# A change to a kernel

A Trainium2 kernel in raw Bass. Each change is traced through the code before it is run; then its result is given, and at the end why.

## The kernel

This version passes the check below. Parts that the changes do not touch are left out, as marked.

~~~python
import concourse.bass as bass
from concourse import mybir
from contextlib import ExitStack
F32 = mybir.dt.float32
BF16 = mybir.dt.bfloat16
I32 = mybir.dt.int32
ALU = mybir.AluOpType
ACT = mybir.ActivationFunctionType
AX = mybir.AxisListType
BATCH, SEQ, D = 2, 1024, 128
TOKENS = BATCH * SEQ
P = 128
TILES = TOKENS // P
BANK = 512
# ... lines 15 to 21 left out
def wait(eng, sem, value):
    if not isinstance(value, int) or value > 0:
        eng.wait_ge(sem, value)
# ... lines 25 to 34 left out
class Kernel:
    def __init__(self, nc, ctx):
        self.nc, self.ctx, self.stage = nc, ctx, 0
        self.x = self.sb("residual", [P, TILES, D])
        self.ident = self.sb("ident", [P, P])
# ... lines 40 to 44 left out
    def sb(self, name, shape, dt=F32, ctx=None):
        return (ctx or self.ctx).enter_context(self.nc.sbuf_tensor(name, shape, dt))
    def ps(self, name, shape, dt=F32, ctx=None):
        return (ctx or self.ctx).enter_context(self.nc.psum_tensor(name, shape, dt))
    def sem(self, name):
        if self.stage_sems is None:
            return self.ctx.enter_context(self.nc.semaphore(name))
        self.stage_sems.append(self.nc.alloc_semaphore(name=name))
# ... lines 53 to 61 left out
    def __init__(self, k, tag, ctx, xn=None):
# ... lines 63 to 69 left out
        self.xn = xn if xn is not None else k.sb(f"xn{tag}", [P, TILES, D], ctx=ctx)
# ... lines 71 to 101 left out
        self.scale = k.sb(f"q_scale{tag}", [P, 2, self.nb], ctx=ctx)
# ... lines 103 to 125 left out
def prepare(k, x_in, w_gate, w_up, w_down):
    nc = k.nc
    with ExitStack() as ctx:
# ... lines 129 to 133 left out
        s_x, s_w, s_zero = k.sem("s_x"), k.sem("s_w"), k.sem("s_zero")
        s_dve, s_y, s_round, s_wq, s_tp = (k.sem(n) for n in ("s_wdve", "s_wy", "s_wround", "s_wq", "s_wtp"))
        k.s_x = s_x
        with nc.Block() as block:
# ... lines 138 to 147 left out
            def _(pool):
                nc.gpsimd.memset(k.ident[:, :], 0.0).then_inc(k.s_ident, 1)
                pool.wait_ge(k.s_ident, 1)
                nc.gpsimd.affine_select(out=k.ident[:, :], in_=k.ident[:, :], compare_op=ALU.not_equal, fill=1.0,
                                        base=0, pattern=[[-1, P]], channel_multiplier=1).then_inc(k.s_ident, 1)
# ... lines 153 to 183 left out
def fp4_ffn(k, tag):
# ... lines 185 to 189 left out
    with ExitStack() as ctx:
        W2 = 2 * FF
        ln = Norm(k, tag, ctx)
# ... lines 193 to 326 left out
def store(k, out):
    nc = k.nc
    s_out = k.sem("s_out")
# ... lines 330 to 334 left out
HEADS = 16
DH = D // HEADS
# ... lines 337 to 341 left out
def transposed_norm(k, tag, xnT, xn=None):
    nc = k.nc
    with ExitStack() as ctx:
        ln = Norm(k, tag, ctx, xn)
# ... lines 346 to 367 left out
def delta_constants(k, ctx):
# ... lines 369 to 371 left out
    k.ones = k.sb("ones", [P, P], ctx=ctx)
    k.pick = k.sb("pick", [P, DH, P], ctx=ctx)
    k.place = k.sb("place", [P, DH, P], ctx=ctx)
    s_m, s_v = k.sem("s_mask"), k.sem("s_maskv")
    with nc.Block() as block:
        @block.gpsimd
        def _(pool):
# ... lines 379 to 382 left out
            nc.gpsimd.affine_select(out=m3(k.same_head), in_=m3(k.ones), compare_op=ALU.is_ge, fill=0.0, base=0,
                                    pattern=[[-DH, HEADS], [0, DH]], channel_multiplier=1).then_inc(s_m, 1)
            pool.wait_ge(s_m, 3)
            nc.gpsimd.affine_select(out=m3(k.same_head), in_=m3(k.same_head), compare_op=ALU.is_ge, fill=0.0,
                                    base=DH - 1, pattern=[[DH, HEADS], [0, DH]], channel_multiplier=-1).then_inc(s_m, 1)
# ... lines 388 to 398 left out
def delta_attention(k, w, tag="_d"):
    nc = k.nc
    v3 = lambda ap: ap.rearrange("p (n t) -> p n t", t=CHUNK)
    with ExitStack() as ctx:
# ... lines 403 to 410 left out
        s_w = k.sem("s_dw")
        with ExitStack() as inner:
            xnT = k.sb("xnT_d", [P, TOKENS], ctx=inner)
# ... lines 414 to 441 left out
def delta_inputs(k, ctx, xnT, wT, gT, gwide, bias, taps, qT, kT, decay, nab, bv):
# ... lines 443 to 445 left out
    NB = TOKENS // BANK
    with ExitStack() as inner:
# ... lines 448 to 462 left out
        with nc.Block() as block:
# ... lines 464 to 504 left out
            def _(act):
# ... lines 506 to 511 left out
                for n in range(3 * BATCH):
                    m, b = n // BATCH, n % BATCH
                    act.wait_ge(s_cv, n + 1)
                    dst = act_out[:, m, b * SEQ:(b + 1) * SEQ]
# ... lines 516 to 527 left out
            def _(dve):
                ch = Chain(dve, s_dve)
                dve.wait_ge(s_pad, 1)
                for n in range(3 * BATCH):
                    m, b = n // BATCH, n % BATCH
                    dve.wait_ge(s_sil, (n + 1) * (SEQ // BANK))
                    dst = conv[:, m, b, :]
# ... lines 535 to 549 left out
                for n in range(NN):
                    m, c = n // NB, n % NB
                    dve.wait_ge(s_back, n + 1)
                    at = slice(c * BANK, (c + 1) * BANK)
                    nc.vector.tensor_tensor((qT, kT)[m][:, at], act_out[:, m, at], ps2[:, n % 4, :],
                                            ALU.mult).then_inc(s_fin, 1)
def delta_keys(k, kT, hist):
    nc = k.nc
    NB = TOKENS // BANK
    PERB = BANK // CHUNK
# ... lines 560 to 587 left out
def delta_scan(k, hist, decay, nab, bv, v3):
    nc = k.nc
    WIDE = NC * DH
    with ExitStack() as ctx:
# ... lines 592 to 602 left out
        def at(ap, t):
# ... lines 604 to 606 left out
        with nc.Block() as block:
# ... lines 608 to 627 left out
            def _(dve):
                dve.wait_ge(s_init, 2)
                for t in range(CHUNK):
                    key = hist[:, 0, t, :]
# ... lines 632 to 734 left out
def delta_out(k, hist, z, v3, oT, woT, bo):
    nc = k.nc
    NB = TOKENS // BANK
    PERB = BANK // CHUNK
    PER_TILE = BANK // P
    with ExitStack() as ctx:
        ps = k.ps("out_ps", [P, NB, BANK], ctx=ctx)
        s_weighed, s_ready, s_o, s_copied, s_y = (k.sem(n) for n in ("s_weighed", "s_ready", "s_o", "s_ocopied", "s_y"))
        rows = hist[:, :, :, :].rearrange("p k t (n e) -> p k n t e", e=DH)
        with nc.Block() as block:
# ... lines 745 to 772 left out
            def _(dve):
                for c in range(NB):
                    at = slice(c * PERB, (c + 1) * PERB)
# ... lines 776 to 793 left out
SLOTS = TILES + EXPERTS
class Moe:
# ... lines 796 to 801 left out
        self.before = k.sb("m_before", [P, P], ctx=ctx)
        self.ones = k.sb("m_ones", [P, P], ctx=ctx)
# ... lines 804 to 806 left out
        self.s_w, self.s_c = k.sem("s_mw"), k.sem("s_mc")
        self.LOADS = 7
    def load(self, k, w):
        nc = k.nc
        with nc.Block() as block:
# ... lines 812 to 822 left out
            def _(pool):
                nc.gpsimd.memset(self.ones[:, :], 1.0).then_inc(self.s_c, 1)
                pool.wait_ge(self.s_c, 1)
                nc.gpsimd.affine_select(out=self.before[:, :], in_=self.ones[:, :], compare_op=ALU.is_gt, fill=0.0,
                                        base=0, pattern=[[1, P]], channel_multiplier=-1)
# ... lines 828 to 830 left out
def moe_ffn(k, moe, rows_dram, result_dram, tag):
    nc = k.nc
    with ExitStack() as ctx:
        where = k.sb(f"where{tag}", [P, TILES], I32, ctx=ctx)
        which = k.sb(f"which{tag}", [P, SLOTS], I32, ctx=ctx)
        s_scattered = k.sem(f"s_scattered{tag}")
        with ExitStack() as inner:
            xn = k.sb(f"xn{tag}", [P, TILES, D], ctx=inner)
            xnT = k.sb(f"xnT{tag}", [P, TOKENS], ctx=inner)
# ... lines 840 to 844 left out
def moe_route(k, moe, xn, xnT, xs, where, which, tag):
    nc = k.nc
    TE = [P, TILES, EXPERTS]
    with ExitStack() as ctx:
# ... lines 849 to 851 left out
        top, score, first = f("top", [P, TILES]), f("score", [P, TILES]), f("first", [P, TILES])
# ... lines 853 to 858 left out
        spot, owner, owner2 = f("spot", [P, TILES]), f("owner", [P, SLOTS]), f("owner2", [P, SLOTS])
        te = lambda ps: ps[:, 0:TILES * EXPERTS].rearrange("p (t e) -> p t e", e=EXPERTS)
        s_lg, s_top, s_sc, s_hot, s_cnt, s_dve = (k.sem(f"{n}{tag}") for n in ("s_lg", "s_top", "s_sc", "s_hot", "s_cnt", "s_rdve"))
        with nc.Block() as block:
            @block.tensor
            def _(pe):
                pe.wait_ge(moe.s_w, moe.LOADS * 16)
# ... lines 866 to 872 left out
                nc.tensor.matmul(counts[:, 1, 0:TILES * EXPERTS], moe.ones[:, :], hot, start=True, stop=True).then_inc(s_cnt, 1)
# ... lines 874 to 878 left out
            def _(dve):
# ... lines 880 to 882 left out
                nc.vector.tensor_reduce(top[:, :], te(logits), AX.X, ALU.max).then_inc(s_top, 1)
# ... lines 884 to 887 left out
                nc.vector.tensor_tensor(onehot[:, :, :], ordered[:, :, :], wide(first[:, :], TE), ALU.is_equal).then_inc(s_hot, 1)
# ... lines 889 to 893 left out
                for step in (1, 2, 4, 8):
                    src, dst = upto[a], upto[1 - a]
# ... lines 896 to 904 left out
                for n, step in enumerate((1, 2, 4)):
                    src, dst = tiles[n], tiles[n + 1]
# ... lines 907 to 920 left out
def moe_shared(k, moe, xnT, xs, where, rows_dram, s_scattered, tag):
    nc = k.nc
    NB = TOKENS // BANK
    with ExitStack() as ctx:
# ... lines 925 to 929 left out
        with nc.Block() as block:
# ... lines 931 to 938 left out
            def _(pe):
# ... lines 940 to 949 left out
                for c in range(NB):
                    for half in range(HALVES):
                        if c >= 1:
                            pe.wait_ge(s_h, HALVES * (c - 1) + half + 1)
                        for m in range(2):
                            ins = nc.tensor.matmul(gu[:, half, m, :], moe.shared_gu[:, m, half * P:(half + 1) * P],
                                                   xnT[:, c * BANK:(c + 1) * BANK], start=True, stop=True)
# ... lines 957 to 979 left out
def moe_routed(k, moe, where, which, rows_dram, result_dram, tag):
# ... lines 981 to 983 left out
    with ExitStack() as ctx:
        rows = k.sb(f"rows{tag}", [P, SLOTS, D], ctx=ctx)
# ... lines 986 to 995 left out
        names = ("s_rowsall", "s_tx", "s_xT", "s_rgu", "s_rsilu", "s_rh", "s_th", "s_hT", "s_ry", "s_rres", "s_stored", "s_backall")
        s_rows, s_tx, s_xT, s_gu, s_silu, s_h, s_th, s_hT, s_y, s_res, s_stored, s_back = (k.sem(f"{n}{tag}") for n in names)
# ... lines 998 to 1000 left out
        with nc.Block() as block:
            @block.sync
            def _(sp):
                for n in range(LOADS):
                    sp.dma_start(rows[:, n * PART:(n + 1) * PART, :], tiled(rows_dram)[:, n * PART:(n + 1) * PART, :]).then_inc(s_rows[n], 16)
# ... lines 1006 to 1009 left out
            def _(pe):
                def to_columns(j):
                    pe.wait_ge(s_rows[j // PART], 16)
                    if j >= 2:
                        pe.wait_ge(s_xT, j - 1)
                    nc.tensor.transpose(tpx[:, j % 2, 0:P], rows[:, j, :], k.ident[:, :]).then_inc(s_tx, 1)
                def gate_up(j):
                    pe.wait_ge(s_xT, j + 1)
# ... lines 1018 to 1021 left out
                def turn_h(j):
# ... lines 1023 to 1025 left out
                    for t in range(HALVES):
                        ins = nc.tensor.transpose(tph[:, j % 2, t * P:(t + 1) * P], h[:, j % 2, t * P:(t + 1) * P], k.ident[:, :])
# ... lines 1028 to 1053 left out
            def _(act):
                def columns(j):
# ... lines 1056 to 1058 left out
                    nc.scalar.copy(rowsT[:, j % 2, :], tpx[:, j % 2, 0:P]).then_inc(s_xT, 1)
# ... lines 1060 to 1099 left out
def clear_rows(k, rows_dram):
    nc = k.nc
    s_z, s_c = k.sem("s_zeroed"), k.sem("s_cleared")
    with ExitStack() as ctx:
        zero = k.sb("zero", [P, D], ctx=ctx)
        with nc.Block() as block:
            @block.vector
            def _(dve):
                nc.vector.memset(zero[:, :], 0.0).then_inc(s_z, 1)
            @block.sync
            def _(sp):
                sp.wait_ge(s_z, 1)
                sp.dma_start(rows_dram.rearrange("(s p) c -> p s c", p=P),
                             zero[:, :].unsqueeze(1).to_broadcast([P, SLOTS, D])).then_inc(s_c, 16)
# ... lines 1114 to 1150 stand in the diff
        if u >= 0:
            order.append((0, u))
        while m < maxima_due(u):
            order.append((1, m))
            m += 1
    place = {x: n for n, x in enumerate(order)}
    return {x: (n % SLOTS_ST, order[n - SLOTS_ST] if n >= SLOTS_ST else None) for x, n in place.items()}
def causal_attention(k, w, parts_dram, tag="_c"):
    nc = k.nc
    NB = TOKENS // BANK
    NQK = 2 * NB
    RING = 4
    ring = ring_table()
    with ExitStack() as ctx:
        QA = k.sb("QA", [P, HEADS, SEQ], BF16, ctx=ctx)
        KA = k.sb("KA", [P, HEADS, SEQ], BF16, ctx=ctx)
        V = k.sb("V", [P, BATCH, QT, HEADS, DH + 1], ctx=ctx)
        wqkv = k.sb("c_wqkv", [P, 3 * D], ctx=ctx)
# ... lines 1169 to 1171 left out
        zb = k.sb("c_zb", [P, P], BF16, ctx=ctx)
        shifted = k.sb("c_shifted", [P, 6, P], BF16, ctx=ctx)
        idm = k.sb("c_idm", [P, 2, P], BF16, ctx=ctx)
        future = k.sb("c_future", [P, 2, P], BF16, ctx=ctx)
        sel = k.sb("c_sel", [P, DH, HEADS, DH], ctx=ctx)
# ... lines 1177 to 1186 stand in the diff
        OT = k.sb("OT", [P, 2, BANK], ctx=ctx)
        YT = k.sb("YT", [P, BATCH, SEQ], ctx=ctx)
        den = k.sb("c_den", [P, 2 * P], ctx=ctx)
        rec = k.sb("c_rec", [P, 2 * P], ctx=ctx)
# ... lines 1191 to 1199 stand in the diff
         s_y) = (
            k.sem(n) for n in ("s_mx", "s_nm", "s_neg", "s_split", "s_ms", "s_tm", "s_tme", "s_row", "s_st", "s_pt",
                               "s_mk", "s_av", "s_ot", "s_den", "s_crec", "s_bc", "s_yn", "s_cy"))
        s_yt = [k.sem("s_yt0"), k.sem("s_yt1")]
        NOUT = 8
        def slot_of(x):
            return bank[:, 2 * ring[x][0]:2 * ring[x][0] + 2, :]
        def free_slot(eng, x):
# ... lines 1208 to 1217 stand in the diff
                sp.dma_start(wqkv[:, :], w["wqkv"]).then_inc(s_w, 16)
                for m in range(2):
                    sp.dma_start(bias[:, m:m + 1], w["bqkv"][m * D:(m + 1) * D].rearrange("(p a) -> p a", a=1)).then_inc(s_w, 16)
                sp.dma_start(wide[:, 0, :], w["bqkv"][2 * D:].rearrange("(a n) -> a n", a=1).to_broadcast([P, D])).then_inc(s_w, 16)
                sp.dma_start(wide[:, 1, :], w["bproj"].rearrange("(a n) -> a n", a=1).to_broadcast([P, D])).then_inc(s_w, 16)
                sp.dma_start(wp[:, :], w["wproj"]).then_inc(s_w, 16)
# ... lines 1224 to 1242 stand in the diff
                        o = HALFP * b + MAXROW
                        sp.dma_start(QA[o:o + PARTS, h, :], nrows[b * PARTS * QT:(b + 1) * PARTS * QT, :]).then_inc(s_row, 16)
                def send_out(h):
                    sp.wait_ge(s_ot, h + 1)
                    for par in range(2):
                        for b in range(BATCH):
                            g = 2 * par + b
                            dst = YT[h * DH:(h + 1) * DH, b, :].rearrange("p (n two c) -> p two n c", two=2, c=P)[:, par]
                            sp.dma_start(dst, OT[32 * g:32 * g + DH, h % 2, :].rearrange("p (n c) -> p n c", c=P)).then_inc(s_yt[h % 2], 16)
                            sp.dma_start(den[h * DH + 2 * g:h * DH + 2 * g + 2, :], OT[32 * g + DH:32 * g + DH + 1, h % 2, :]
                                         ).then_inc(s_yt[h % 2], 16)
                rows = outs = 0
# ... lines 1255 to 1260 stand in the diff
                        outs += 1
# ... lines 1262 to 1269 stand in the diff
                pool.wait_ge(s_set, 5)
                for n, base in enumerate((0, HALFP, -HALFP)):
                    nc.gpsimd.affine_select(out=shifted[:, n, :], in_=zb[:, :], compare_op=ALU.not_equal, fill=1.0, base=base,
                                            pattern=[[-1, P]], channel_multiplier=1).then_inc(s_set, 1)
                    nc.gpsimd.affine_select(out=shifted[:, 3 + n, :], in_=zb[:, :], compare_op=ALU.is_ge, fill=MASKED, base=base,
                                            pattern=[[-1, P]], channel_multiplier=1).then_inc(s_set, 1)
                pool.wait_ge(s_set, 11)
                for n, t in enumerate((idm, future)):
                    for half, s, shift in ((0, 0, 0), (0, 1, 1), (1, 0, 2), (1, 1, 0)):
                        at = slice(HALFP * half, HALFP * (half + 1))
                        nc.gpsimd.tensor_copy(t[at, s, :], shifted[at, 3 * n + shift, :]).then_inc(s_set, 1)
                pool.wait_ge(s_set, 19)
# ... lines 1282 to 1291 stand in the diff
                                        ALU.add).then_inc(s_bias, 1)
# ... lines 1293 to 1314 stand in the diff
                        split(rows)
                        rows += 1
                    if u >= 0:
                        causal(u)
            @block.vector
            def _(dve):
                ln.on_vector_stats(Chain(dve, s_ldve))
                ln.on_vector_apply(dve)
                def low(n):
                    dve.wait_ge(s_mid, n + 1)
                    nc.vector.tensor_tensor(parts[:, n % RING, 2, :], rest[:, n % RING, :], parts[:, n % RING, 1, :],
                                            ALU.subtract).then_inc(s_lo, 1)
                for n in range(NQK):
                    m = n % 2
                    dve.wait_ge(s_hi, n + 1)
                    if n >= RING:
                        dve.wait_ge(s_lo, n - RING + 1)
                    nc.vector.scalar_tensor_tensor(rest[:, n % RING, :], bank[:, 4 + n % RING, :], bias[:, m:m + 1],
                                                   parts[:, n % RING, 0, :], ALU.add, ALU.subtract).then_inc(s_rest, 1)
                    if n >= 1:
                        low(n - 1)
                low(NQK - 1)
                dve.wait_ge(s_set, 4)
                for g in range(4):
                    dve.wait_ge(s_v, g + 1)
                    b, j0 = g * 4 // QT, g * 4 % QT
# ... lines 1341 to 1357 stand in the diff
                for b in range(BATCH):
                    for par in range(2):
                        g = 2 * par + b
                        dve.wait_ge(s_bc, 2 * b + par + 1)
                        y = YT[:, b, :].rearrange("p (n two c) -> p two n c", two=2, c=P)[:, par]
                        nc.vector.tensor_tensor(y, y, bank[:, g, :].rearrange("p (n c) -> p n c", c=P), ALU.mult).then_inc(s_yn, 1)
                dve.wait_ge(s_bias, 1)
                for g in range(4):
                    dve.wait_ge(s_y, g + 1)
                    xr = k.x[:, 4 * g:4 * g + 4, :].rearrange("p t c -> p (t c)")
                    nc.vector.tensor_tensor(xr, xr, bank[:, 4 + g, :], ALU.add)
            @block.scalar
            def _(act):
                def columns(c):
                    act.wait_ge(s_t, c + 1)
                    nc.scalar.copy(xnT[:, c * BANK:(c + 1) * BANK], bank[:, c, :]).then_inc(s_xT, 1)
                def middle(n):
                    act.wait_ge(s_rest, n + 1)
                    nc.scalar.copy(parts[:, n % RING, 1, :], rest[:, n % RING, :]).then_inc(s_mid, 1)
                act.wait_ge(s_w, 6 * 16)
                columns(0)
                for n in range(NQK):
                    m, r = n % 2, n % RING
                    if m == 0 and n // 2 + 1 < NB:
                        columns(n // 2 + 1)
                    act.wait_ge(s_qk, n + 1)
                    wait(act, s_out[r], 16 * (n // RING))
                    nc.scalar.activation(parts[:, r, 0, :], bank[:, 4 + r, :], ACT.Identity, bias=bias[:, m:m + 1]).then_inc(s_hi, 1)
                    if n >= 1:
                        middle(n - 1)
                middle(NQK - 1)
                act.preload_act_table(ACT.Exp)
                def rows_out(h):
                    act.wait_ge(s_tm, h + 1)
# ... lines 1392 to 1410 stand in the diff
                    while outs < outs_due(u):
                        copy_out(outs)
                        outs += 1
            @block.tensor
            def _(pe):
# ... lines 1416 to 1422 stand in the diff
                    for m in range(2):
                        n = 2 * c + m
                        wait(pe, s_rest, n - RING + 1)
                        nc.tensor.matmul(bank[:, 4 + n % RING, :], wqkv[:, m * D:(m + 1) * D], xnT[:, c * BANK:(c + 1) * BANK],
                                         start=True, stop=True).then_inc(s_qk, 1)
                pe.wait_ge(s_w, 6 * 16)
                turn_tiles(0)
                for c in range(NB):
                    if c + 1 < NB:
# ... lines 1432 to 1438 stand in the diff
                pe.wait_ge(s_vcopy, 4)
                pe.wait_ge(s_rest, NQK)
                pe.wait_ge(s_set, 19)
# ... lines 1442 to 1462 stand in the diff
                    wait(pe, s_tme, h)
# ... lines 1464 to 1493 stand in the diff
                    if u >= 0:
                        score_item(u)
                    while maxima < maxima_due(u):
                        max_item(maxima)
                        maxima += 1
                    while rows < rows_due(u):
                        max_to_rows(rows)
                        rows += 1
                    while values < values_due(u):
# ... lines 1503 to 1505 left out
                for b in range(BATCH):
                    for par in range(2):
                        g = 2 * par + b
                        for half in range(2):
                            ins = nc.tensor.matmul(bank[:, g, half * 2 * P:(half + 1) * 2 * P], sel[:, 2 * g + half].rearrange("p h d -> p (h d)"),
                                                   rec[:, :], start=True, stop=True)
                        ins.then_inc(s_bc, 1)
                pe.wait_ge(s_ot, HEADS)
# ... lines 1514 to 1520 stand in the diff
def build_program(nc, a, out):
    with ExitStack() as ctx:
# ... lines 1523 to 1529 stand in the diff
            clear_rows(k, rows_dram)
            k.in_stage(fp4_ffn, "_f1")
            k.in_stage(delta_attention, a)
            k.in_stage(fp4_ffn, "_f2")
        moe = Moe(k, ctx)
        moe.load(k, a)
        k.in_stage(moe_ffn, moe, rows_dram, result_dram, "_m1")
        k.in_stage(causal_attention, a, parts_dram)
        k.in_stage(moe_ffn, moe, rows_dram, result_dram, "_m2")
        store(k, out)
def kernel(**inputs):
# ... lines 1541 to 1543 left out
    d0 = {n[len("L0_attn_"):]: np.asarray(v) for n, v in inputs.items() if n.startswith("L0_attn_")}
# ... lines 1545 to 1558 left out
    arrays = {n: np.ascontiguousarray(v) for n, v in arrays.items()}
    nc = bacc.Bacc("TRN2", target_bir_lowering=False, num_devices=1)
    aps = {n: nc.dram_tensor(f"in_{n}", v.shape, mybir.dt.from_np(v.dtype), kind="ExternalInput").ap()
           for n, v in arrays.items()}
    out = nc.dram_tensor("out", (BATCH, SEQ, D), F32, kind="ExternalOutput").ap()
    build_program(nc, aps, out)
    r = run_bass_kernel_spmd(nc, [{f"in_{n}": v for n, v in arrays.items()}], core_ids=[0])
    return r.results[0]["out"]
~~~

## The check

Each version is built for the chip and then run in the instruction-level simulator with its race detector on. The run must end, and the outputs must be finite and agree with the reference within bounds. A version can fail by a data race, a semaphore race, a deadlock, NaN or inf, wrong values, a read of memory that it has not written, or a refusal by the build. The simulator fills memory that was never written with NaN and refuses most reads of bytes that still belong to an earlier tile. The race detector takes semaphore waits and drains, with what follows from them, as order. Queue order serves between TensorE's matmuls and transposes, except in the row-tile case below; on another engine it does not order a compute instruction's write after an earlier compute instruction's read, whatever the distance. It also counts as data races, when nothing orders them, two engines on one PSUM bank and 32-partition quadrant, reads included; two matmuls from different row tiles of one tiling mode into one bank and quadrant; and two Pool instructions in which different Q7 cores both read or both write the same 16 partitions, the cores being counted from each operand's start partition. A wait on an engine's compute instruction covers its earlier compute instructions. Most reads of SBUF or PSUM bytes last written under another tensor's name are refused, padding included.

## Change 1, to the kernel above

~~~diff
--- before.py
+++ after.py
@@ -1114,37 +1114,57 @@
                 sp.wait_ge(s_c, 16)
 QT = SEQ // P
 PARTS = 3
-KPART = (0, 1, 2, 0, 1, 0)
-QPART = (0, 0, 0, 1, 1, 2)
-MAXROW = len(QPART) * DH
+COPIES = (((0, 0, 3), (3, 0, 2), (5, 0, 1)), ((3, 0, 3), (0, 1, 2), (1, 0, 1), (2, 0, 1)))
+PRODUCTS = 6
+MAXROW = PRODUCTS * DH
 HALFP = P // BATCH
 SCALE = float(DH) ** -0.5
-TWO_ONES = 1.0 + 0x3F80 / 2.0 ** 23
 MASKED = -1e30
-PIECES = [(j, par) for j in range(QT) for par in range(2) if (j + 1 - par) // 2 < QT // 2]
-MAXIMA = [(i, lo, min(lo + BANK, (i + 1) * P)) for i in range(QT) for lo in range(0, (i + 1) * P, BANK)]
-NST, NMX = len(PIECES), len(MAXIMA)
-ALONE = BANK // P
+BIG = 3e38
+HALFQ = QT // 2
+PLACE = [i if i < HALFQ else QT + HALFQ - 1 - i for i in range(QT)]
+def queries_of(j, par):
+    spots = sorted(PLACE[i] // 2 for i in range(j, QT) if PLACE[i] % 2 == par)
+    return spots[0], len(spots)
+ITEMS = [[(0, 0)], [(0, 1)], [(1, 0), (6, 0)], [(1, 1)], [(2, 0), (7, 0)], [(2, 1), (5, 1)], [(3, 0), (4, 0)], [(3, 1), (6, 1)],
+         [(5, 0), (4, 1)]]
+VALUES = [(0, 1), (2, 3), (4, 5), (6, 7), (8,)]
+def runs_of(i):
+    return [(i, x) for x in list(range(min(i + 1, HALFQ))) + (list(range(PLACE[i], QT)) if i >= HALFQ else [])]
+BLOCKS = [x for p in range(HALFQ) for x in runs_of(p) + runs_of(QT - 1 - p)]
+NST, NMX = len(ITEMS), len(BLOCKS) // HALFQ
 AHEAD = NMX + 5
 SETTLE = 3
 BEHIND = 2
+MASKS = [[k for k, (j, par) in enumerate(item) if PLACE[j] % 2 == par] for item in ITEMS]
+NMASK = sum(map(bool, MASKS))
 SLOTS_ST = 3
 PRING = 6
-GROUPS = ((0, 1), (1, 2), (2, 4), (4, 8), (8, 16))
-def first_block(j, par):
-    return (j + 1 - par) // 2
+GROUPS = ((0, 1), (1, 2), (2, 4), (4, 8), (8, 12), (12, 16))
+EARLY = 3
+def pieces_of(u):
+    at, out = 0, []
+    for j, par in ITEMS[u % NST]:
+        f, n = queries_of(j, par)
+        out.append((j, par, f, at, n * P))
+        at += n * P
+    return u // NST, out
+def masks_through(u):
+    return u // NST * NMASK + sum(map(bool, MASKS[:u % NST + 1]))
+def group_with(u):
+    return u // NST * len(VALUES) + next(g for g, items in enumerate(VALUES) if u % NST in items)
 def maxima_due(u):
-    return min(HEADS * NMX, AHEAD + (u + 1) * NMX // NST)
+    return min(HEADS * NMX, AHEAD + u + 1)
 ENDED = min(u for u in range(HEADS * NST) if maxima_due(u) == HEADS * NMX)
 def rows_due(u):
     return HEADS if u >= ENDED + SETTLE else max(0, (maxima_due(u) - SETTLE) // NMX)
 def values_due(u):
     if u >= HEADS * NST - 1:
-        return HEADS * QT
+        return HEADS * len(VALUES)
     done = max(0, u + 1 - BEHIND)
-    return done // NST * QT + sum((j, 1) in PIECES[:done % NST] for j in range(QT))
+    return done // NST * len(VALUES) + sum(items[-1] < done % NST for items in VALUES)
 def outs_due(u):
-    return values_due(u - 1) // QT
+    return values_due(u - 1) // len(VALUES)
 def ring_table():
     order, m = [], 0
     for u in range(-1, HEADS * NST):
@@ -1177,10 +1197,13 @@
         xnT = k.sb("xnT_c", [P, TOKENS], ctx=ctx)
         rest = k.sb("qk_rest", [P, RING, BANK], ctx=ctx)
         parts = k.sb("qk_parts", [P, RING, PARTS, BANK], BF16, ctx=ctx)
-        negmax = k.sb("negmax", [P, 2, QT, BATCH], ctx=ctx)
-        second = k.sb("negmax_second", [P, 2, QT - ALONE, BATCH], ctx=ctx)
+        blockmax = k.sb("blockmax", [P, 2, BATCH, len(BLOCKS)], ctx=ctx)
+        runmax = k.sb("runmax", [P, 2, BATCH, len(BLOCKS)], ctx=ctx)
+        fresh = k.sb("c_fresh", [P, BATCH, len(BLOCKS)], ctx=ctx)
+        negmax = k.sb("negmax", [P, BATCH, QT], ctx=ctx)
         left = k.sb("nm_left", [P, BATCH, QT], ctx=ctx)
         nparts = k.sb("nparts", [P, 2, BATCH, PARTS, QT], BF16, ctx=ctx)
+        ones = k.sb("c_ones", [PARTS, SEQ], BF16, ctx=ctx)
         nrows = k.sb("nrows", [BATCH * PARTS * QT, P], BF16, ctx=ctx)
         zeros = k.sb("zeros16", [P, BATCH * QT], ctx=ctx)
         PT = k.sb("PT", [P, PRING, BATCH, BANK], ctx=ctx)
@@ -1191,9 +1214,9 @@
         bank = k.ps("c_bank", [P, 8, BANK], ctx=ctx)
         ln = Norm(k, tag, ctx)
         O, tm = bank[:, 6, :], bank[:, 7, :].bitcast(BF16)
-        (s_w, s_ldve, s_t, s_xT, s_qk, s_hi, s_rest, s_mid, s_lo, s_v, s_vcopy, s_set, s_fill, s_bias) = (
+        (s_w, s_ldve, s_t, s_xT, s_qk, s_hi, s_rest, s_mid, s_lo, s_v, s_vcopy, s_set, s_fill, s_bias, s_ones, s_fresh) = (
             k.sem(n) for n in ("s_cw", "s_cldve", "s_ct", "s_cxT", "s_qk", "s_hi", "s_rest", "s_mid", "s_lo", "s_v",
-                               "s_vcopy", "s_cset", "s_cfill", "s_cbias"))
+                               "s_vcopy", "s_cset", "s_cfill", "s_cbias", "s_cones", "s_cfresh"))
         s_out = [k.sem(f"s_parts{r}") for r in range(RING)]
         s_gat = [k.sem(f"s_gather{g}") for g in range(len(GROUPS))]
         (s_mx, s_nm, s_neg, s_split, s_ms, s_tm, s_tme, s_row, s_st, s_pt, s_mk, s_av, s_ot, s_den, s_rec, s_bc, s_yn,
@@ -1208,10 +1231,6 @@
             before = ring[x][1]
             if before is not None:
                 eng.wait_ge((s_pt, s_nm)[before[0]], before[1] + 1)
-        def piece(u):
-            h, (j, par) = u // NST, PIECES[u % NST]
-            f = first_block(j, par)
-            return h, j, par, f, (QT // 2 - f) * P
         with nc.Block() as block:
             @block.sync
             def _(sp):
@@ -1224,19 +1243,26 @@
                 for n in range(NQK):
                     c, m = n // 2, n % 2
                     sp.wait_ge(s_lo, n + 1)
-                    sp.dma_start(parts_dram[m, :, :, :, c * BANK:(c + 1) * BANK], parts[:, n % RING, :, :]).then_inc(s_out[n % RING], 16)
+                    for s0, part, count in COPIES[m]:
+                        for s in range(count):
+                            sp.dma_start(parts_dram[m, :, s0 + s, :, c * BANK:(c + 1) * BANK],
+                                         parts[:, n % RING, part + s, :]).then_inc(s_out[n % RING], 16)
+                    if n == 0:
+                        sp.wait_ge(s_ones, 1)
+                        for b in range(BATCH):
+                            o = HALFP * b + MAXROW
+                            sp.dma_start(KA[o:o + PARTS, :, :], ones[:, :].unsqueeze(1).to_broadcast([PARTS, HEADS, SEQ])).then_inc(s_fill, 16)
                 for r in range(RING):
-                    sp.wait_ge(s_out[r], 16 * NQK // RING)
-                sp.wait_ge(s_fill, 2)
-                for g, (h0, h1) in enumerate(GROUPS):
+                    sp.wait_ge(s_out[r], 16 * PRODUCTS * NQK // RING)
+                def gather(g):
+                    h0, h1 = GROUPS[g]
                     for b in range(BATCH):
-                        at = slice(b * SEQ, (b + 1) * SEQ)
-                        for s, part in enumerate(QPART):
-                            sp.dma_start(QA[HALFP * b + s * DH:HALFP * b + (s + 1) * DH, h0:h1, :],
-                                         parts_dram[0, h0:h1, :, part, at].rearrange("h d t -> d h t")).then_inc(s_gat[g], 16)
-                        for s, part in enumerate(KPART):
-                            sp.dma_start(KA[HALFP * b + s * DH:HALFP * b + (s + 1) * DH, h0:h1, :],
-                                         parts_dram[1, h0:h1, :, part, at].rearrange("h d t -> d h t")).then_inc(s_gat[g], 16)
+                        o, at = HALFP * b, slice(b * SEQ, (b + 1) * SEQ)
+                        for m, dst in enumerate((QA, KA)):
+                            sp.dma_start(dst[o:o + MAXROW, h0:h1, :], parts_dram[m, h0:h1, :, :, at].rearrange("h s d t -> (s d) h t")
+                                         ).then_inc(s_gat[g], 16)
+                for g in range(EARLY):
+                    gather(g)
                 def send_rows(h):
                     sp.wait_ge(s_tme, h + 1)
                     for b in range(BATCH):
@@ -1255,6 +1281,8 @@
                 for u in range(-1, HEADS * NST + 1):
                     while rows < rows_due(u):
                         send_rows(rows)
+                        if EARLY + rows < len(GROUPS):
+                            gather(EARLY + rows)
                         rows += 1
                     while outs < outs_due(u):
                         send_out(outs)
@@ -1262,8 +1290,15 @@
             @block.gpsimd
             def _(pool):
                 nc.gpsimd.memset(ln.halfpow[:, :], -0.5).then_inc(s_set, 1)
+                nc.gpsimd.memset(ones[:, :], 1.0).then_inc(s_ones, 1)
                 nc.gpsimd.memset(zeros[:, :], 0.0).then_inc(s_set, 1)
                 nc.gpsimd.memset(zb[:, :], 0.0).then_inc(s_set, 1)
+                nc.gpsimd.memset(fresh[:, :, :], -BIG).then_inc(s_fresh, 1)
+                pool.wait_ge(s_fresh, 1)
+                for p in range(HALFQ):
+                    first = (2 * HALFQ + 1) * p
+                    nc.gpsimd.memset(fresh[:, :, first], BIG).then_inc(s_fresh, 1)
+                    nc.gpsimd.memset(fresh[:, :, first + p + 1], BIG).then_inc(s_fresh, 1)
                 nc.gpsimd.memset(V[:, :, :, :, DH:DH + 1].rearrange("p b j h a -> p (b j h a)"), 1.0).then_inc(s_set, 1)
                 nc.gpsimd.tensor_copy(sel[:, :, :, :], k.ident[:, :].rearrange("p (h s) -> p s h", s=DH).unsqueeze(3).to_broadcast(
                     [P, DH, HEADS, DH])).then_inc(s_set, 1)
@@ -1282,10 +1317,6 @@
                 pool.wait_ge(ln.s_var, 1)
                 nc.gpsimd.tensor_tensor(ln.rstd[:, :], ln.var[:, :], ln.halfpow[:, :], ALU.pow).then_inc(ln.s_rstd, 1)
                 pool.wait_ge(ln.s_rstd, 1)
-                for b in range(BATCH):
-                    o = HALFP * b + 32
-                    nc.gpsimd.memset(KA[o:o + 32, :, :].rearrange("p h t -> p (h t)").bitcast(F32), TWO_ONES).then_inc(s_fill, 1)
-                    pool.wait_ge(s_fill, b + 1)
                 pool.wait_ge(s_w, 6 * 16)
                 pool.wait_ge(ln.s_xn, TILES)
                 nc.gpsimd.tensor_tensor(k.x[:, :, :], k.x[:, :, :], wide[:, 1, :].unsqueeze(1).to_broadcast([P, TILES, D]),
@@ -1293,22 +1324,29 @@
                 def split(h):
                     pool.wait_ge(s_neg, h + 1)
                     wait(pool, s_tm, h - 1)
-                    nm, lf, q = negmax[:, h % 2].rearrange("p i b -> p b i"), left[:, :, :], nparts[:, h % 2]
+                    nm, lf, q = negmax[:, :, :], left[:, :, :], nparts[:, h % 2]
                     z = zeros[:, :].rearrange("p (b i) -> p b i", i=QT)
+                    run = runmax[:, h % 2]
+                    nc.gpsimd.tensor_copy(nm[:, :, 0:HALFQ], run[:, :, 0:(2 * HALFQ + 2) * (HALFQ - 1) + 1:2 * HALFQ + 2])
+                    nc.gpsimd.tensor_copy(nm[:, :, HALFQ:], run[:, :, 2 * HALFQ::2 * HALFQ + 1]).then_inc(s_split, 1)
+                    pool.wait_ge(s_split, 4 * h + 1)
                     nc.gpsimd.tensor_tensor(q[:, :, 0, :], nm, z, ALU.add).then_inc(s_split, 1)
-                    pool.wait_ge(s_split, 3 * h + 1)
+                    pool.wait_ge(s_split, 4 * h + 2)
                     nc.gpsimd.tensor_tensor(lf, nm, q[:, :, 0, :], ALU.subtract).then_inc(s_split, 1)
-                    pool.wait_ge(s_split, 3 * h + 2)
+                    pool.wait_ge(s_split, 4 * h + 3)
                     nc.gpsimd.tensor_tensor(q[:, :, 1, :], lf, z, ALU.add).then_inc(s_split, 1)
-                    pool.wait_ge(s_split, 3 * h + 3)
+                    pool.wait_ge(s_split, 4 * h + 4)
                     nc.gpsimd.tensor_tensor(q[:, :, 2, :], lf, q[:, :, 1, :], ALU.subtract).then_inc(s_ms, 1)
                 def causal(u):
-                    h, j, par, f, n = piece(u)
-                    if par == j % 2:
+                    _, pieces = pieces_of(u)
+                    starts = [pieces[m][3] + P * (PLACE[pieces[m][0]] // 2 - pieces[m][2]) for m in MASKS[u % NST]]
+                    if starts:
                         pool.wait_ge(s_pt, u + 1)
-                        diag = PT[:, u % PRING, :, 0:P]
-                        nc.gpsimd.affine_select(out=diag, in_=diag, compare_op=ALU.is_ge, fill=0.0, base=0,
-                                                pattern=[[0, BATCH], [1, P]], channel_multiplier=-1).then_inc(s_mk, 1)
+                        for n, at in enumerate(starts):
+                            diag = PT[:, u % PRING, :, at:at + P]
+                            ins = nc.gpsimd.affine_select(out=diag, in_=diag, compare_op=ALU.is_ge, fill=0.0, base=0,
+                                                          pattern=[[0, BATCH], [1, P]], channel_multiplier=-1)
+                        ins.then_inc(s_mk, 1)
                 rows = 0
                 for u in range(-1, HEADS * NST):
                     while rows < (HEADS if u >= ENDED else maxima_due(u) // NMX):
@@ -1341,17 +1379,19 @@
                     nc.vector.tensor_tensor(V[:, b, j0:j0 + 4, :, 0:DH], bank[:, g, :].rearrange("p (j h d) -> p j h d", j=4, d=DH),
                                             wide[:, 0, :].rearrange("p (h d) -> p h d", d=DH).unsqueeze(1).to_broadcast([P, 4, HEADS, DH]),
                                             ALU.add).then_inc(s_vcopy, 1)
+                dve.wait_ge(s_fresh, 1 + 2 * HALFQ)
                 for m in range(HEADS * NMX):
-                    h, (i, lo, hi) = m // NMX, MAXIMA[m % NMX]
-                    if m % NMX == 0:
+                    h, n = m // NMX, m % NMX
+                    if n == 0:
+                        wait(dve, s_neg, h - 1)
+                    dve.wait_ge(s_mx, m + 1)
+                    nc.vector.tensor_reduce(blockmax[:, h % 2, :, HALFQ * n:HALFQ * (n + 1)],
+                                            slot_of((1, m)).rearrange("p b (n c) -> p b n c", c=P), AX.X, ALU.max, negate=True).then_inc(s_nm, 1)
+                    if n == NMX - 1:
+                        dve.wait_ge(s_nm, m + 1)
                         wait(dve, s_ms, h - 1)
-                    dve.wait_ge(s_mx, m + 1)
-                    dst = negmax[:, h % 2, i, :] if lo == 0 else second[:, h % 2, i - ALONE, :]
-                    nc.vector.tensor_reduce(dst, slot_of((1, m))[:, :, 0:hi - lo], AX.X, ALU.max, negate=True).then_inc(s_nm, 1)
-                    if m % NMX == NMX - 1:
-                        dve.wait_ge(s_nm, m + 1)
-                        nc.vector.tensor_tensor(negmax[:, h % 2, ALONE:, :], negmax[:, h % 2, ALONE:, :], second[:, h % 2, :, :],
-                                                ALU.min).then_inc(s_neg, 1)
+                        nc.vector.tensor_tensor_scan(runmax[:, h % 2].rearrange("p b n -> p (b n)"), fresh[:, :, :].rearrange("p b n -> p (b n)"),
+                                                     blockmax[:, h % 2].rearrange("p b n -> p (b n)"), 0.0, ALU.max, ALU.min).then_inc(s_neg, 1)
                 for r in range(2):
                     dve.wait_ge(s_yt[r], 16 * NOUT * HEADS // 2)
                 nc.vector.reciprocal(rec[:, :], den[:, :]).then_inc(s_rec, 1)
@@ -1392,19 +1432,16 @@
                     wait(act, s_row, 16 * BATCH * h)
                     nc.scalar.copy(nrows[:, :], tm[0:BATCH * PARTS * QT, 0:P]).then_inc(s_tme, 1)
                 def copy_out(h):
-                    act.wait_ge(s_av, (h + 1) * QT)
+                    act.wait_ge(s_av, (h + 1) * len(VALUES))
                     wait(act, s_yt[h % 2], 16 * NOUT * (h // 2))
                     nc.scalar.copy(OT[:, h % 2, :], O).then_inc(s_ot, 1)
                 rows = outs = 0
                 for u in range(-1, HEADS * NST + 1):
                     if 0 <= u < HEADS * NST:
-                        h, j, par, f, n = piece(u)
                         act.wait_ge(s_st, u + 1)
                         if u >= PRING:
-                            hb, jb, _, _, _ = piece(u - PRING)
-                            act.wait_ge(s_av, hb * QT + jb + 1)
-                        nc.scalar.activation(PT[:, u % PRING, :, 0:n], slot_of((0, u))[:, :, 0:n], ACT.Exp,
-                                             scale=SCALE).then_inc(s_pt, 1)
+                            act.wait_ge(s_av, group_with(u - PRING) + 1)
+                        nc.scalar.activation(PT[:, u % PRING, :, :], slot_of((0, u)), ACT.Exp, scale=SCALE).then_inc(s_pt, 1)
                     while rows < rows_due(u):
                         rows_out(rows)
                         rows += 1
@@ -1416,7 +1453,8 @@
                 def turn_tiles(c):
                     for t in range(4 * c, 4 * c + 4):
                         pe.wait_ge(ln.s_xn, t + 1)
-                        ins = nc.tensor.transpose(bank[:, c, (t % 4) * P:(t % 4 + 1) * P], ln.xn[:, t, :], k.ident[:, :])
+                        o = PLACE[t % QT] % HALFQ * P
+                        ins = nc.tensor.transpose(bank[:, c, o:o + P], ln.xn[:, t, :], k.ident[:, :])
                     ins.then_inc(s_t, 1)
                 def project(c):
                     pe.wait_ge(s_xT, c + 1)
@@ -1432,7 +1470,8 @@
                         turn_tiles(c + 1)
                     project(c)
                 for t in range(TILES):
-                    ins = nc.tensor.matmul(bank[:, t // 4, (t % 4) * D:(t % 4 + 1) * D], xnT[:, t * P:(t + 1) * P], wqkv[:, 2 * D:],
+                    o = (t // QT * QT + PLACE[t % QT]) * P
+                    ins = nc.tensor.matmul(bank[:, t // 4, (t % 4) * D:(t % 4 + 1) * D], xnT[:, o:o + P], wqkv[:, 2 * D:],
                                            start=True, stop=True)
                     if t % 4 == 3:
                         ins.then_inc(s_v, 1)
@@ -1442,21 +1481,25 @@
                 def group_of(h):
                     return next(g for g, (h0, h1) in enumerate(GROUPS) if h0 <= h < h1)
                 def max_item(m):
-                    h, (i, lo, hi) = m // NMX, MAXIMA[m % NMX]
-                    last = hi == (i + 1) * P
+                    h, blocks = m // NMX, BLOCKS[HALFQ * (m % NMX):HALFQ * (m % NMX + 1)]
                     if m % NMX == 0:
-                        pe.wait_ge(s_gat[group_of(h)], 16 * 12 * BATCH)
+                        pe.wait_ge(s_gat[group_of(h)], 16 * 2 * BATCH)
                     free_slot(pe, (1, m))
                     out = slot_of((1, m))
-                    for b in range(BATCH):
-                        at = slice(HALFP * b, HALFP * b + MAXROW)
-                        ins = nc.tensor.matmul(out[:, b, 0:hi - lo], QA[at, h, i * P:(i + 1) * P], KA[at, h, lo:hi], start=True, stop=not last)
-                    if last:
-                        for s in range(2):
-                            for b in range(BATCH):
-                                at = slice(HALFP * b, HALFP * (b + 1))
-                                ins = nc.tensor.matmul(out[:, b, hi - lo - P:hi - lo], idm[at, s, :], future[at, s, :],
-                                                       start=False, stop=s == 1)
+                    starts = [n for n in range(HALFQ) if n == 0 or blocks[n] != (blocks[n - 1][0], blocks[n - 1][1] + 1)]
+                    for n, end in zip(starts, starts[1:] + [HALFQ]):
+                        i, spot = blocks[n]
+                        for b in range(BATCH):
+                            at = slice(HALFP * b, HALFP * b + MAXROW)
+                            ins = nc.tensor.matmul(out[:, b, n * P:end * P], QA[at, h, PLACE[i] * P:(PLACE[i] + 1) * P],
+                                                   KA[at, h, spot * P:(spot + end - n) * P], start=True, stop=True, skip_group_check=True)
+                    for n, (i, spot) in enumerate(blocks):
+                        if spot == PLACE[i]:
+                            for s in range(2):
+                                for b in range(BATCH):
+                                    at = slice(HALFP * b, HALFP * (b + 1))
+                                    ins = nc.tensor.matmul(out[:, b, n * P:(n + 1) * P], idm[at, s, :], future[at, s, :],
+                                                           start=False, stop=s == 1, skip_group_check=True)
                     ins.then_inc(s_mx, 1)
                 def max_to_rows(h):
                     pe.wait_ge(s_ms, h + 1)
@@ -1464,30 +1507,32 @@
                     nc.tensor.transpose(tm[0:BATCH * PARTS * QT, 0:P], nparts[:, h % 2].rearrange("p b s i -> p (b s i)"),
                                         shifted[:, 0, :]).then_inc(s_tm, 1)
                 def score_item(u):
-                    h, j, par, f, n = piece(u)
+                    h, pieces = pieces_of(u)
                     if u % NST == 0:
                         pe.wait_ge(s_row, 16 * BATCH * (h + 1))
+                        if h == 0:
+                            pe.wait_ge(s_fill, 16 * BATCH)
                     free_slot(pe, (0, u))
                     out = slot_of((0, u))
-                    for b in range(BATCH):
-                        at = slice(HALFP * b, HALFP * b + MAXROW + PARTS)
-                        q = QA[at, h, :].rearrange("p (n two c) -> p two n c", two=2, c=P)[:, par, f:, :]
-                        ins = nc.tensor.matmul(out[:, b, 0:n], KA[at, h, j * P:(j + 1) * P], q, start=True, stop=True)
+                    for j, par, f, o, n in pieces:
+                        for b in range(BATCH):
+                            at = slice(HALFP * b, HALFP * b + MAXROW + PARTS)
+                            q = QA[at, h, :].rearrange("p (n two c) -> p two n c", two=2, c=P)[:, par, f:f + n // P, :]
+                            ins = nc.tensor.matmul(out[:, b, o:o + n], KA[at, h, PLACE[j] * P:(PLACE[j] + 1) * P], q, start=True, stop=True)
                     ins.then_inc(s_st, 1)
                 def value_group(a):
-                    h, j = a // QT, a % QT
-                    mine = [p for p in range(NST) if PIECES[p][0] == j]
-                    pe.wait_ge(s_pt, h * NST + mine[-1] + 1)
-                    pe.wait_ge(s_mk, a + 1)
-                    if j == 0:
+                    h, items = a // len(VALUES), VALUES[a % len(VALUES)]
+                    last = h * NST + items[-1]
+                    pe.wait_ge(s_pt, last + 1)
+                    pe.wait_ge(s_mk, masks_through(last))
+                    if items[0] == 0:
                         wait(pe, s_ot, h)
-                    for p in mine:
-                        u = h * NST + p
-                        _, _, par, f, n = piece(u)
+                    todo = [(k, u, x) for u in (h * NST + i for i in items) for k, x in enumerate(pieces_of(u)[1])]
+                    for k, u, (j, par, f, o, n) in sorted(todo, key=lambda x: x[0]):
                         for b in range(BATCH):
                             g = 2 * par + b
-                            ins = nc.tensor.matmul(O[32 * g:32 * g + DH + 1, f * P:], V[:, b, j, h, :], PT[:, u % PRING, b, 0:n],
-                                                   start=(j == 0), stop=(j == QT - 2 + par), skip_group_check=True)
+                            ins = nc.tensor.matmul(O[32 * g:32 * g + DH + 1, f * P:f * P + n], V[:, b, j, h, :], PT[:, u % PRING, b, o:o + n],
+                                                   start=(j == 0), stop=(a % len(VALUES) == len(VALUES) - 1), skip_group_check=True)
                     ins.then_inc(s_av, 1)
                 maxima = rows = values = 0
                 for u in range(-1, HEADS * NST):
@@ -1514,7 +1559,8 @@
                 for t in range(TILES):
                     if t % QT == 0:
                         pe.wait_ge(s_yn, 2 * (t // QT + 1))
-                    ins = nc.tensor.matmul(bank[:, 4 + t // 4, (t % 4) * D:(t % 4 + 1) * D], YT[:, t // QT, (t % QT) * P:(t % QT + 1) * P],
+                    o = PLACE[t % QT] * P
+                    ins = nc.tensor.matmul(bank[:, 4 + t // 4, (t % 4) * D:(t % 4 + 1) * D], YT[:, t // QT, o:o + P],
                                            wp[:, :], start=True, stop=True)
                     if t % 4 == 3:
                         ins.then_inc(s_y, 1)
@@ -1523,7 +1569,7 @@
         k = Kernel(nc, ctx)
         rows_dram = nc.dram_tensor("sorted_rows", (SLOTS * P, D), F32, kind="Internal").ap()
         result_dram = nc.dram_tensor("sorted_results", (SLOTS * P, D), F32, kind="Internal").ap()
-        parts_dram = nc.dram_tensor("qk_parts_dram", (2, HEADS, DH, PARTS, TOKENS), BF16, kind="Internal").ap()
+        parts_dram = nc.dram_tensor("qk_parts_dram", (2, HEADS, PRODUCTS, DH, TOKENS), BF16, kind="Internal").ap()
         with ExitStack() as first:
             k.ffn_weights(first)
             prepare(k, a["x"], a["w_gate"], a["w_up"], a["w_down"])
~~~

### Trace

1. The diff, hunk by hunk.
- Constants: adds `COPIES`, `PRODUCTS`=6, `PLACE`, `ITEMS`, `VALUES`, `BLOCKS`; NST and NMX change; `GROUPS` has 6 entries; the due functions change.
- Buffers: `blockmax`, `runmax`, `fresh` and `ones` are new; `negmax` is smaller; `second` goes.
- Semaphores: `s_ones` and `s_fresh` are new. `piece` is removed.
- sync: the single store of `parts` becomes one DMA per product; `ones` goes by DMA to KA; the gathers merge and some move after `send_rows`.
- gpsimd: memsets of `ones` and `fresh`; the KA memset goes; `split` gains two copies; `causal` masks several blocks.
- vector: block maxima, then a scan.
- scalar: `copy_out` and the PT guard change; the exp is 512 wide.
- tensor: tiles move to `PLACE` order; `max_item`, `score_item`, `value_group` and the last projection change.
- DRAM: `parts_dram` becomes (2, 16, 6, 8, 2048).

2. Tables by hand. `PLACE` = [0,1,2,3,7,6,5,4]. `queries_of` gives (0,0):(0,4), (1,0):(1,3), (6,0):(2,1), (2,1):(1,3), (5,1):(2,1), (3,0):(2,2), (4,0):(2,2), (4,1):(2,2), (5,0):(2,2). Each of the 9 items totals 4 blocks, 512 columns. The 15 pieces all appear once. `BLOCKS` holds 4×9=36, so NMX=9. The full-width exp therefore reads only written columns.

3. Are the Q and K product rows stored right? The loop is `for s0, part, count in COPIES[m]`, then `for s in range(count)`, storing `parts[:, n % RING, part + s, :]` to `parts_dram[m, :, s0 + s, ...]`. For m=0 (n=0): slots 0,1,2 get parts 0,1,2; slots 3,4 get 0,1; slot 5 gets 0. That is six DMAs, each slot once.
For m=1 (n=1), `((3, 0, 3), (0, 1, 2), (1, 0, 1), (2, 0, 1))`: slots 3,4,5 get 0,1,2. Then slots 0,1 get parts 1,2. Then slot 1 gets part 0, and slot 2 gets part 0. That is seven DMAs, and slot 1 is written twice for the same `c*BANK:(c+1)*BANK` columns, once from part 2 and once from part 0.

4. Does anything order the two writes of slot 1? Both are issued by `sp`, back to back, after one `sp.wait_ge(s_lo, n + 1)`; no wait stands inside the loop. The Trainium skill's DMA page says two DMAs through one engine or queue are not ordered in completion, and that only the completion semaphore orders them. The writes to `parts_dram[1, :, 1, :, 0:512]` are thus an unordered write-write pair. It repeats for n=3, 5 and 7. This is met on every schedule.

5. The count follows: `sp.wait_ge(s_out[r], 16 * PRODUCTS * NQK // RING)` is 16·6·8/4=192. For r=0 (n=0,4) there are 12 DMAs, 192, which agrees. For r=1 (n=1,5) there are 14, 224. The wait of 192 can pass with two DMAs outstanding, so the gathers may also read DRAM rows still being written.

6. Ring reuse of `parts`. The unchanged scalar line is `wait(act, s_out[r], 16 * (n // RING))`. At n=4 that waits for 16, when one n now posts 96. Five of the six DMAs that read `parts[:, 0]` may still run while `nc.scalar.activation(parts[:, r, 0, :], ...)` overwrites it. Before, one DMA posted exactly 16. The same value 16 can be met by a mixture of increments from several DMAs in flight, so it is also a semaphore fault. It comes later than n=1.

7. KA ones: `memset(ones)` then `s_ones`, `sp.wait_ge(s_ones, 1)`, DMAs to rows 48..50 and 112..114, and `pe.wait_ge(s_fill, 16 * BATCH)` at h=0. Both DMAs make 32. The score contracts 51 rows and the maxima 48, so unwritten rows 51..63 are not read. Closed.

8. Gather counts: 2 batches × 2 tensors = 4 DMAs, and the wait is 16·2·2=64. Group 3 (heads 4..7) is issued after `send_rows(0)`, group 5 after `send_rows(2)`. These match `EARLY + rows`.

9. Maxima in PSUM. Item 0 has blocks (0,0),(7,0),(7,1),(7,2), so two `start=True` matmuls per bank. The second clears the written bits of the whole bank in those quadrants, as the PSUM page of the Trainium skill states. Then the mask matmul with `start=False` on block 0 overwrites the scores instead of adding. Does it break values? The block becomes 0 or -1e30, so the shift is max(0, other blocks). A softmax shift cancels against the denominator unless the exponent overflows; with scale 0.354 that needs unshifted scores near 250. The input sizes are not printed. It is a fault of stabilisation, probably harmless.

10. The scan: `fresh` is BIG at 0,1,9,11,18,21,27,31, which are the run starts. Max with BIG, then min with `blockmax`, resets; otherwise it keeps a running minimum of negated maxima. Run ends are 0,10,20,30 and 8,17,26,35, as sliced in `split`. `s_fresh` reaches 1+8=9, the value waited for. Reuse of `blockmax` is covered by `s_neg` ≥ h-1 and of `runmax` by `s_ms` ≥ h-1.

11. `split`: four `s_split` increments per head, waits 4h+1 to 4h+4. The first copy is covered by the second's increment. The negmax reads of head h-1 are behind the wait on 4(h-1)+3. Closed.

12. Values: j=0 covers all 512 columns with start in each of four quadrants; later groups add at `f * P`. Both parities take their last part in group 4. PT slot u-6 is guarded by `group_with(u - PRING) + 1`; for u=6 that is group 0, due once two items are done. No cycle appears. YT is in `PLACE` order and the last matmul reads `PLACE[t % QT] * P`.

13. Weighing. The doubled store to slot 1 at n=1 is the first fault and needs no unlucky timing: two DRAM writes have no wait between them. The early reuse of `parts` at n=4 is another unordered pair, with a semaphore flavour. Wrong values could follow, but the race should be reported earlier. The forecast is a data race in DRAM on `parts_dram`.

Verdict before the run: it fails with a data race (chance of passing: 4 in 100).

### Result

The version failed with a semaphore race.

~~~text
SemaphoreRace: Activation (I-6990) waits for semaphore $133 s_parts0 >= 16, which can be met by SP (I-5770) (incremented it to 16) and also by SP (I-5774) (incremented it to 80): on hardware the wait may pass after either.
~~~

## Trying a fix

Step 6 found it: `s_parts0 >= 16` is Activation's wait at n=4, while SP's I-5770 and I-5774 are stores of n=0, which post 96. The wait needs `PRODUCTS`. Step 5's count needs the surplus slot 1 store of steps 3 and 4 removed: `(0, 1, 1)` keeps K part 1.

~~~diff
--- before.py
+++ after.py
@@ -1115,5 +1115,5 @@
 QT = SEQ // P
 PARTS = 3
-COPIES = (((0, 0, 3), (3, 0, 2), (5, 0, 1)), ((3, 0, 3), (0, 1, 2), (1, 0, 1), (2, 0, 1)))
+COPIES = (((0, 0, 3), (3, 0, 2), (5, 0, 1)), ((3, 0, 3), (0, 1, 1), (1, 0, 1), (2, 0, 1)))
 PRODUCTS = 6
 MAXROW = PRODUCTS * DH
@@ -1422,5 +1422,5 @@
                         columns(n // 2 + 1)
                     act.wait_ge(s_qk, n + 1)
-                    wait(act, s_out[r], 16 * (n // RING))
+                    wait(act, s_out[r], 16 * PRODUCTS * (n // RING))
                     nc.scalar.activation(parts[:, r, 0, :], bank[:, 4 + r, :], ACT.Identity, bias=bias[:, m:m + 1]).then_inc(s_hi, 1)
                     if n >= 1:
~~~

Every n now posts six increments of 16. Activation waits for 96, and the stores of n+4 come after that wait through `s_lo`; the final 192 is the exact total. The six Q and K slot pairs are the original six products. The remaining risk is the maximum of step 9, where a later `start=True` clears bits before the mask is added: it weakens the softmax shift and should stay within bounds. A hidden race elsewhere is less likely. Chance of passing: 77 in 100.

The patched version passed the check.

The run confirms the two edits together; neither was tested alone, and the patched version was not run on a chip. The patch cures the fault: 96 and 192 are exact totals, and slot 1 has one writer. It gives up nothing of the change but a surplus store. The maxima of step 9 remain to mend: `start=True` only on the first run of a bank would keep the scores under the mask (not run).

## Why change 1 failed

The Trainium skill's DMA page gives the rule: DMAs in flight that share a semaphore can fill each other's count, so only the full total shows that all have landed. Before the change one `dma_start` per n posted 16, and 16 at n=4 could only mean that the slot's single store had finished.

A chip would be harmed too (not run): the activation can overwrite `parts[:, 0, 0, :]` while stores of part 0 still read it, giving wrong Q products.

The trace in hindsight. Step 6 reached the cause, and step 13 ranked it below the doubled store "at n=1", calling it an unordered pair "with a semaphore flavour". It assumed that the earlier place in the loop is reported first. A wait for 16 against 96 from six unordered stores does not depend on timing either, and it deserved equal rank. Step 4's double write of slot 1 is real in the code: `(0, 1, 2)` and `(1, 0, 1)` overlap. The run did not report it first, and whether it would be reported alone is not run.

Step 6's "five of the six" is loose. The activation writes part 0, which three of the six stores read; `middle` and `low` overwrite parts 1 and 2 later. The increments may also be mixed from all six, so not even one store need have finished.

In the patched version slot 1 is written once, and step 5's 192 against 224 becomes 192 against 192. Step 9 is right about the clearing but names overflow alone: a shift of 0 is too high for a row whose scores are all far below zero, and there every exponential, and so the denominator, can underflow to 0.

To carry over. When one DMA that posts to a shared semaphore is split into several, recount every wait on that semaphore, also those on other engines in unchanged lines. A value below the full total of the DMAs in flight says nothing about which of them finished.
